# Layouts of the one-hot operands and expansion tiles that build the gather indices in the sparse second layer

A Trainium2 kernel in Tile, reviewed for correctness before it was run.

## The reference

~~~python
import numpy as np
import jax
import jax.numpy as jnp
def _softmax(x, axis=-1):
    return jax.nn.softmax(x, axis=axis)
def _gelu(x):
    return jax.nn.gelu(x, approximate=True)
def _silu(x):
    return jax.nn.silu(x)
def _sigmoid(x):
    return jax.nn.sigmoid(x)
def _layernorm(x, axis=-1, eps=1e-5):
    m = jnp.mean(x, axis=axis, keepdims=True)
    v = jnp.var(x, axis=axis, keepdims=True)
    return (x - m) / jnp.sqrt(v + eps)
def _scatter_add(tgt, idx, src, axis=0):
    return tgt.at[idx].add(src)
def _segment_sum(src, seg, n):
    return jax.ops.segment_sum(src, seg, n)
kernel_name = 'mk_adj_resnorm_d2_adj_256_42c066'
def setup_inputs(seed: int = 0):
    np.random.seed(seed)
    _w = jnp.asarray
    def _rec_inputs():
        import jax
        import jax.numpy as jnp
        _gk = jax.random.key(seed)
        x = 7.22e-05 + 1 * jax.random.normal(jax.random.fold_in(_gk, 1), (16, 1024, 256), jnp.float32)
        _w = (1.0 + jnp.arange(1024, dtype=jnp.float32)) ** -0.5
        _w = _w / _w.mean()
        _pij = jnp.clip(0.00390625 * _w[:, None] * _w[None, :], 0.0, 1.0)
        _a = jax.random.uniform(jax.random.fold_in(_gk, 2), (16, 1024, 1024)) < _pij
        _af = _a.astype(jnp.float32)
        adj = _af
        return x, adj
    x, adj = _rec_inputs()
    def _L0_gnn_setup():
        import jax, jax.numpy as jnp
        import numpy as np
        EPS = 1e-05
        ALPHA = 0.2
        def _bn(x, gamma, beta):
            red = tuple(range(x.ndim - 1))
            mean = jnp.mean(x, axis=red, keepdims=True)
            var = jnp.mean(jnp.square(x - mean), axis=red, keepdims=True)
            return (x - mean) * jax.lax.rsqrt(var + EPS) * gamma + beta
        key = jax.random.key(seed)
        ks = jax.random.split(key, 5)
        B, N, Fin, Fout = (32, 1024, 256, 256)
        h = jax.random.normal(ks[0], (B, N, Fin), dtype=jnp.float32)
        adj = (jax.random.uniform(ks[1], (B, N, N), dtype=jnp.float32) > 0.9).astype(jnp.float32)
        W = jax.random.normal(ks[2], (Fout, Fin), dtype=jnp.float32) * (1.0 / np.sqrt(Fin))
        a1 = jax.random.normal(ks[3], (Fout,), dtype=jnp.float32) * 0.1
        a2 = jax.random.normal(ks[4], (Fout,), dtype=jnp.float32) * 0.1
        return {'h': h, 'adj': adj, 'W': W, 'a1': a1, 'a2': a2, 'g1': jnp.ones((N,), jnp.float32), 'b1': jnp.zeros((N,), jnp.float32), 'g2': jnp.ones((N,), jnp.float32), 'b2': jnp.zeros((N,), jnp.float32), 'g3': jnp.ones((Fout,), jnp.float32), 'b3': jnp.zeros((Fout,), jnp.float32)}
    _L0_gnn_all = _L0_gnn_setup()
    _L0_gnn_in = {k: v for k, v in _L0_gnn_all.items() if k in ('W', 'a1', 'a2', 'g1', 'b1', 'g2', 'b2', 'g3', 'b3', )}
    del _L0_gnn_all
    def _L1_gnn_setup():
        import jax, jax.numpy as jnp
        import numpy as np
        B, N, F = (2, 2048, 256)
        OUT = 256
        H = 4
        NEG_SLOPE = 0.2
        key = jax.random.key(seed)
        ks = jax.random.split(key, 10)
        inputs = jax.random.normal(ks[0], (B, N, F), dtype=jnp.float32)
        adj = jax.random.bernoulli(ks[1], 0.02, (B, N, N)).astype(jnp.float32)
        adj = jnp.maximum(adj, jnp.eye(N, dtype=jnp.float32)[None])
        adj_seq = jax.random.normal(ks[2], (B, N, N), dtype=jnp.float32)
        s = 1.0 / np.sqrt(F)
        W = jax.random.normal(ks[3], (H, F, OUT), dtype=jnp.float32) * s
        so = 1.0 / np.sqrt(OUT)
        w1 = jax.random.normal(ks[4], (H, OUT), dtype=jnp.float32) * so
        b1 = jnp.zeros((H,), dtype=jnp.float32)
        w2 = jax.random.normal(ks[5], (H, OUT), dtype=jnp.float32) * so
        b2 = jnp.zeros((H,), dtype=jnp.float32)
        alpha = jnp.full((H,), 0.5, dtype=jnp.float32)
        bias = jnp.zeros((H, OUT), dtype=jnp.float32)
        return {'inputs': inputs, 'adj': adj, 'adj_seq': adj_seq, 'W': W, 'w1': w1, 'b1': b1, 'w2': w2, 'b2': b2, 'alpha': alpha, 'bias': bias}
    _L1_gnn_all = _L1_gnn_setup()
    _L1_gnn_in = {k: v for k, v in _L1_gnn_all.items() if k in ('W', 'w1', 'b1', 'w2', 'b2', 'alpha', 'bias', )}
    del _L1_gnn_all
    return {
        "x": x,
        "adj": adj,
        "L0_gnn_W": _L0_gnn_in["W"],
        "L0_gnn_a1": _L0_gnn_in["a1"],
        "L0_gnn_a2": _L0_gnn_in["a2"],
        "L0_gnn_g1": _L0_gnn_in["g1"],
        "L0_gnn_b1": _L0_gnn_in["b1"],
        "L0_gnn_g2": _L0_gnn_in["g2"],
        "L0_gnn_b2": _L0_gnn_in["b2"],
        "L0_gnn_g3": _L0_gnn_in["g3"],
        "L0_gnn_b3": _L0_gnn_in["b3"],
        "L1_gnn_W": _L1_gnn_in["W"],
        "L1_gnn_w1": _L1_gnn_in["w1"],
        "L1_gnn_b1": _L1_gnn_in["b1"],
        "L1_gnn_w2": _L1_gnn_in["w2"],
        "L1_gnn_b2": _L1_gnn_in["b2"],
        "L1_gnn_alpha": _L1_gnn_in["alpha"],
        "L1_gnn_bias": _L1_gnn_in["bias"],
    }
def reference(x, adj, L0_gnn_W, L0_gnn_a1, L0_gnn_a2, L0_gnn_g1, L0_gnn_b1, L0_gnn_g2, L0_gnn_b2, L0_gnn_g3, L0_gnn_b3, L1_gnn_W, L1_gnn_w1, L1_gnn_b1, L1_gnn_w2, L1_gnn_b2, L1_gnn_alpha, L1_gnn_bias):
    import jax
    import jax.numpy as jnp
    def _L0_gnn_ref(h, adj, W, a1, a2, g1, b1, g2, b2, g3, b3):
        import jax, jax.numpy as jnp
        import numpy as np
        EPS = 1e-05
        ALPHA = 0.2
        def _bn(x, gamma, beta):
            red = tuple(range(x.ndim - 1))
            mean = jnp.mean(x, axis=red, keepdims=True)
            var = jnp.mean(jnp.square(x - mean), axis=red, keepdims=True)
            return (x - mean) * jax.lax.rsqrt(var + EPS) * gamma + beta
        Wh = jnp.einsum('bnf,of->bno', h, W)
        ei = Wh @ a1
        ej = Wh @ a2
        att = ei[:, :, None] + ej[:, None, :]
        att = _bn(att, g1, b1)
        att = jnp.where(att >= 0, att, ALPHA * att)
        att = _bn(att, g2, b2)
        att = jax.nn.softmax(att, axis=2)
        att = att * adj
        h_prime = jnp.einsum('bij,bjo->bio', att, Wh)
        h_prime = _bn(h_prime, g3, b3)
        return jax.nn.elu(h_prime)
    def _L1_gnn_ref(inputs, adj, adj_seq, W, w1, b1, w2, b2, alpha, bias):
        import jax, jax.numpy as jnp
        import numpy as np
        B, N, F = (2, 2048, 256)
        OUT = 256
        H = 4
        NEG_SLOPE = 0.2
        bias_mat = -1000000000.0 * (1.0 - adj)
        coefs_adj = jax.nn.softmax(adj_seq, axis=-1)
        def head(Wh, w1h, b1h, w2h, b2h, ah, bh):
            fts = jnp.einsum('bnf,fo->bno', inputs, Wh)
            f1 = fts @ w1h + b1h
            f2 = fts @ w2h + b2h
            logits = f1[:, :, None] + f2[:, None, :]
            coefs_logits = jax.nn.softmax(jax.nn.leaky_relu(logits, NEG_SLOPE) + bias_mat, axis=-1)
            coefs = ah * coefs_logits + (1.0 - ah) * coefs_adj
            vals = jnp.einsum('bnm,bmo->bno', coefs, fts) + bh
            return jax.nn.elu(vals + inputs)
        outs = jax.vmap(head)(W, w1, b1, w2, b2, alpha, bias)
        return jnp.mean(outs, axis=0)
    x = _layernorm(x + _L0_gnn_ref(x, adj, L0_gnn_W, L0_gnn_a1, L0_gnn_a2, L0_gnn_g1, L0_gnn_b1, L0_gnn_g2, L0_gnn_b2, L0_gnn_g3, L0_gnn_b3), axis=-1)
    x = _layernorm(x + _L1_gnn_ref(x, adj, adj, L1_gnn_W, L1_gnn_w1, L1_gnn_b1, L1_gnn_w2, L1_gnn_b2, L1_gnn_alpha, L1_gnn_bias), axis=-1)
    return x
~~~

## The kernel before

This version passed the check below.

Parts that the change does not touch are left out, as marked.

~~~python
from contextlib import ExitStack
import concourse.bass as bass
import concourse.tile as tile
from concourse import mybir
from concourse.masks import make_identity
from concourse._compat import with_exitstack
F32 = mybir.dt.float32
BF16 = mybir.dt.bfloat16
F32R = mybir.dt.float32r
FP16 = mybir.dt.float16
I32 = mybir.dt.int32
U32 = mybir.dt.uint32
AF = mybir.ActivationFunctionType
ALU = mybir.AluOpType
AX = mybir.AxisListType
PSUM = bass.MemoryType.PSUM
P = 128
EPS = 1e-5
SLOPE = 0.2
E1 = 1.718281828459045
TINY = 1.0e-30
@with_exitstack
# ... lines 23 to 44 left out
):
    nc = tc.nc
    B, N, F = x.shape
    H = W.shape[0]
    K = N // P
    C = F // P
    HALF = 512
    NH = N // HALF
    KH = HALF // P
    cpool = ctx.enter_context(tc.tile_pool(name="cpool", bufs=1))
    dpool = ctx.enter_context(tc.tile_pool(name="dpool", bufs=1, space=bass.MemoryType.DRAM))
    ident = cpool.tile([P, P], F32, name="ident")
    make_identity(nc, ident)
    mhalf = cpool.tile([P, 1], F32, name="mhalf")
    nc.vector.memset(mhalf, -0.5)
    vecs = cpool.tile([P, P], F32, name="vecs")
    s3 = cpool.tile([P, C], F32, name="s3")
    t3 = cpool.tile([P, C], F32, name="t3")
    h_dram = [dpool.tile([P, C, N], F32, name=f"h_dram_{b}") for b in range(B)]
    wh_dram = [dpool.tile([P, K, F], F32, name=f"wh_dram_{b}") for b in range(B)]
    th_dram = dpool.tile([B, N], F32, name="th_dram")
    ec_dram = dpool.tile([B, N], F32, name="ec_dram")
    u_dram = [dpool.tile([N // P, H, 125], F32, name=f"u_dram_{b}") for b in range(B)]
    v_dram = [dpool.tile([H, N // P, 3], F32, name=f"v_dram_{b}") for b in range(B)]
    a_dram = [dpool.tile([H, N], F32, name=f"a_dram_{b}") for b in range(B)]
    adj16 = [dpool.tile([N, N], BF16, name=f"adj16_{b}") for b in range(B)]
    class Casts:
        def __init__(self):
            self.n = 0
            self.mark = cpool.tile([1, 1], F32, name="mark")
# ... lines 75 to 91 left out
    QB, NB = 25, 5
    NQ = K * NB + 1
    LEVELS = [1] * (NQ - 1) + [3]
    LO = 2
    WB = F1 + 2 * H
    XW = WB + NQ
    FAINT = 1.0e-20
    xe_dram = [dpool.tile([N + 2, XW], F32, name=f"xe_dram_{i}") for i in range(2)]
    ones16 = cpool.tile([P, P], BF16, name="ones16")
    nc.vector.memset(ones16, 1.0)
    tri16 = cpool.tile([P, P], BF16, name="tri16")
# ... lines 103 to 106 left out
    far16 = cpool.tile([P, P], BF16, name="far16")
    nc.vector.tensor_scalar(far16, ident, 2048.0, None, ALU.mult)
    caps = cpool.tile([P, NQ], F32, name="caps")
    most = cpool.tile([P, NQ], F32, name="most")
# ... lines 111 to 113 left out
    with tc.tile_pool(name="ipool", bufs=1) as ipool:
        zero = ipool.tile([1, XW], F32, name="zero")
# ... lines 116 to 118 left out
    def mask(pool, b, nm):
        mt = pool.tile([P, K, N], BF16, tag="mt", name=f"{nm}_{b}")
# ... lines 121 to 125 left out
    W1s = cpool.tile([P, C, H, F], F32, name="W1s")
    bias1 = cpool.tile([P, H, F], F32, name="bias1")
    fb_bc = cpool.tile([P, 2 * H], F32, name="fb_bc")
    al_bc = cpool.tile([P, H], F32, name="al_bc")
    om_bc = cpool.tile([P, H], F32, name="om_bc")
    neg1 = cpool.tile([P, 1], F32, name="neg1")
    WW = cpool.tile([P, C, 2 * H], F32, name="WW")
    xs1 = cpool.tile([P, K, B, 2 * H], F32, name="xs1")
    xw_dram = dpool.tile([N, B * 2 * H], F32, name="xw_dram")
    ones = cpool.tile([P, P], F32, name="ones")
    nc.vector.memset(ones, 1.0)
    ones_r = cpool.tile([P, P], F32R, name="ones_r")
    nc.scalar.copy(ones_r, ones)
    XB = 5
    def load1w(wp):
        wbc = wp.tile([P, 2, H, F], F32, tag="x", name="wbc", bufs=XB)
# ... lines 142 to 149 left out
    def vectors1(wp, wbc):
        for fc in range(C):
            for s in range(2):
                for h in range(H):
                    prod = wp.tile([P, F], F32, tag="prod", name=f"wprod_{fc}_{s}_{h}", bufs=2)
# ... lines 155 to 158 left out
    def centred1(wp, wps):
        pc = wps.tile([P, 2 * H], F32, tag="aps", name="pc")
        for fc in range(C):
            nc.tensor.matmul(pc, ones, WW[:, fc, :], start=(fc == 0), stop=(fc == C - 1))
        mc = wp.tile([P, 2 * H], F32, name="mc")
# ... lines 164 to 167 left out
    def shifted1():
        for lo, hi in ((1, 113), (113, P)):
            nc.sync.dma_start(W1s[lo:hi, 0], W[:, lo - 1 : hi - 1, :].rearrange("h p o -> p h o"))
        nc.sync.dma_start(W1s[:, 1], W[:, P - 1 : F - 1, :].rearrange("h p o -> p h o"))
    TW = P + 2 * H
    QR = (H + 1) * QB
    IW = cpool.tile([P, C, TW], F32, name="IW")
    MX = cpool.tile([P, H, QB], F32, name="MX")
    ibits = cpool.tile([P, QB], I32, name="ibits")
    every = cpool.tile([P, 1], I32, name="every")
    add16 = cpool.tile([P, K, NB + 1], BF16, name="add16")
    cols = cpool.tile([P, K, NQ], FP16, name="cols")
    in8 = cpool.tile([P, 8], F32, name="in8")
    in8h = cpool.tile([P, 8], FP16, name="in8h")
    in16h = cpool.tile([P, 16], FP16, name="in16h")
    far = cpool.tile([P, 24], FP16, name="far")
    spare = cpool.tile([P, 8, 8], F32, name="spare")
    low = cpool.tile([P, K, 48], FP16, name="low")
    act = cpool.tile([P, K + 1, NQ], BF16, name="act")
    lanes = cpool.tile([P, 16, 8], FP16, name="lanes")
    xr = [cpool.tile([1, XW], F32, name=f"xr_{i}") for i in range(2)]
    wt0 = cpool.tile([P, K, NQ], F32, name="wt0")
    wl0 = cpool.tile([P, 2, K], F32, name="wl0")
    t31 = cpool.tile([P, C], F32, name="t31")
    def constants1(wp):
        wl = wp.tile([P, H, F], F32, tag="el", name="wl", bufs=2)
# ... lines 194 to 200 left out
        MY = wp.tile([P, H, QB], F32, name="MY")
# ... lines 202 to 211 left out
        bits = wp.tile([P, QB], F32, name="bits")
# ... lines 213 to 217 left out
        add = wp.tile([P, K, NB + 1], F32, name="add")
        pick = wp.tile([P, NB, QB], F32, name="pick")
# ... lines 220 to 227 left out
        rest = wp.tile([P, 3], F32, name="rest1")
        nc.vector.tensor_copy(rest[:, 0:LO], ident[:, 0:LO])
        nc.vector.tensor_copy(rest[:, LO:3], ident[:, P - 1 : P])
        last = wp.tile([P, K, 3], F32, name="last")
# ... lines 232 to 234 left out
        )
        nc.vector.tensor_reduce(add[:, :, NB], last, AX.X, ALU.add)
        nc.vector.tensor_copy(add16, add)
        yield
        jj = wp.tile([P, K, NQ], I32, name="jj")
        nc.gpsimd.iota(jj, pattern=[[P, K], [0, NQ]], base=-N, channel_multiplier=1)
        nc.vector.tensor_copy(cols, jj)
        nc.vector.tensor_reduce(in8, ident.rearrange("p (r q) -> p q r", q=8), AX.X, ALU.add)
        nc.vector.tensor_copy(in8h, in8)
        in16 = wp.tile([P, 16], F32, name="in16")
        nc.vector.tensor_reduce(in16, ident.rearrange("p (r q) -> p r q", q=8), AX.X, ALU.add)
        nc.vector.tensor_copy(in16h, in16)
        for i in range(24):
            nc.vector.memset(far[:, i : i + 1], float(2048 + 16 * i))
        yield
        nc.vector.memset(spare, float(N))
        nc.vector.memset(spare[0:1, 0:NB, :], float(N + 1))
        nc.vector.memset(spare[0:1, NB, 0:1], float(N + 1))
        nc.vector.memset(low, 99.0)
        nc.vector.memset(act, 0.0)
        for i in range(16):
            nc.vector.memset(lanes[:, i], float(i))
        yield
        for i in range(2):
            nc.vector.memset(xr[i][:, 0:1], float(N) / E1)
            nc.vector.memset(xr[i][:, F : F1 + H], 0.0)
            nc.vector.memset(xr[i][:, F1 + H : WB], FAINT)
# ... lines 262 to 299 left out
    with ExitStack() as l0:
        mpool = l0.enter_context(tc.tile_pool(name="mpool", bufs=3))
        spool = l0.enter_context(tc.tile_pool(name="spool", bufs=1))
        qpool = l0.enter_context(tc.tile_pool(name="qpool", bufs=1))
        eT = spool.tile([P, B, K, 2], F32, name="eT")
        ec = spool.tile([P, B, K], F32, name="ec")
        s1 = spool.tile([P, K], F32, name="s1")
        c1 = spool.tile([P, K, B], F32, name="c1")
        u2 = spool.tile([P, K], F32, name="u2")
        v2 = spool.tile([P, K], F32, name="v2")
        def small(pool, name, shape):
            return pool.tile([P, *shape], F32, name=name)
        F2 = F + 2
        FX = F2 + 2 * H
        epool = l0.enter_context(tc.tile_pool(name="epool", bufs=1))
        wh, ebs, mts = {}, {}, {}
        LATE = 6
        ORDER = list(range(2, B)) + [0, 1]
        xw = spool.tile([P, K, B, 2 * H], F32, name="xw")
        WX = spool.tile([P, C, FX], F32, name="WX")
        ORDERED = {
# ... lines 321 to 323 left out
        def load(b):
            wh[b] = epool.tile([P, K, F], F32, tag="wh", name=f"wh_{b}", bufs=2)
            nc.sync.dma_start(wh[b], wh_dram[b])
        def queries(b):
            ebs[b] = epool.tile([P, N], F32, tag="eb", name=f"eb_{b}", bufs=2)
            nc.sync.dma_start(ebs[b], ec_dram[b].partition_broadcast(P))
        def room():
            held = {}
            late = ORDER[B - LATE :]
            for n, of in enumerate((0, 2)):
                t = mpool.tile([P, K, N], BF16, tag="mt", name=f"held_m{n}")
# ... lines 335 to 339 left out
            for n in range(2):
                t = wh[n] = epool.tile([P, K, F], F32, tag="wh", name=f"wh_{n}", bufs=2)
# ... lines 342 to 348 left out
        with tc.tile_pool(name="apool", bufs=1) as apool, tc.tile_pool(
            name="aps", bufs=2, space=PSUM
        ) as aps, tc.tile_pool(name="aps_w", bufs=4, space=PSUM) as aps_w, tc.manual_schedule(
            engines=ORDERED
        ):
            made = constants1(apool)
            OC = FX - F
            CASTS = {9: 0, 10: 1, 11: 2, 12: 2, 13: 2, 14: 0, 15: 0}
            KK = 2
            xin, xTs, wxs, pxs, pes, els = {}, {}, {}, {}, {}, {}
            def load_x(b):
                xin[b] = apool.tile([P, K, F], F32, tag="x", name=f"x0_{b}", bufs=XB)
                nc.sync.dma_start(xin[b], x[b].rearrange("(k p) f -> p k f", p=P))
            rows = [apool.tile([P, P], F32, name=f"rows_{i}") for i in range(2)]
# ... lines 363 to 375 left out
            NA = col["a2"][1]
            w0 = apool.tile([P, C, F], F32, name="w0")
# ... lines 378 to 382 left out
            def turn(b, kk):
                px = pxs[b, kk] = aps.tile([P, KK, C, P], F32, tag="px", name=f"px0_{b}_{kk}")
# ... lines 385 to 393 left out
                else:
                    xT = apool.tile([P, KK, C, P], F32, tag="xT", name=f"xT0_{b}_{kk}", bufs=3)
                xTs[b, kk] = xT
                nc.scalar.copy(xT, px)
            def product(b, kk):
                if b in held:
                    return
                if kk == 0:
                    wxs[b] = apool.tile([P, K, FX], F32, tag="wx", name=f"wx_{b}", bufs=3)
                for k in range(KK):
                    n = kk * KK + k
                    pw = aps_w.tile([P, FX], F32, tag="w", name=f"pw0_{b}_{n}")
# ... lines 406 to 411 left out
            def logits(b, hf):
                ps = aps_w.tile([OC, HALF], F32, tag="w", name=f"pl0_{b}_{hf}")
# ... lines 414 to 418 left out
                if hf == 0:
                    els[b] = apool.tile([OC, N], F32, tag="el", name=f"el_{b}", bufs=2)
                nc.vector.tensor_copy(els[b][:, hf * HALF : (hf + 1) * HALF], ps)
            def turned_logits(b):
                pe = pes[b] = aps.tile([P, K, OC], F32, tag="aps", name=f"pe_{b}")
# ... lines 424 to 450 left out
            pv = aps.tile([P, P], F32, tag="aps", name="pv_0")
# ... lines 452 to 454 left out
            for fc in range(C):
                pt = aps.tile([P, F + 2], F32, tag="aps", name=f"pw_{fc}")
# ... lines 457 to 474 left out
            KN = K // KK
            items = [(b, kk) for b in ORDER for kk in range(KN)]
            for n, (b, kk) in enumerate(items):
# ... lines 478 to 488 left out
                if n == 5:
                    pv = aps.tile([P, P], F32, tag="aps", name="pv_1")
# ... lines 491 to 497 left out
        with tc.tile_pool(name="bpool", bufs=1) as bpool, tc.tile_pool(
            name="bps", bufs=2, space=PSUM
        ) as bps, tc.tile_pool(name="bps_t", bufs=2, space=PSUM) as bps_t, tc.tile_pool(
            name="bps_w", bufs=4, space=PSUM
        ) as bps_w, tc.manual_schedule(engines=ORDERED):
            class Late:
                def __init__(self):
                    self.n = 0
                def make(self, count, shared):
                    for _ in range(count):
# ... lines 508 to 510 left out
                        pw = bps_w.tile([P, F], F32, tag="w", name=f"pw0_{b}_{k}")
# ... lines 512 to 525 left out
            def column_sums(name, src):
                ps = bps.tile([P, B, K], F32, tag="s", name=f"p{name}")
# ... lines 528 to 535 left out
            def to_rows(dst, src, nm):
                ps = bps.tile([B * K, P], F32, tag="s", name=f"prow_{nm}")
                nc.tensor.transpose(ps, src, ident)
                rows_sb = qpool.tile([B * K, P], F32, name=f"rows_{nm}")
                nc.scalar.copy(rows_sb, ps)
                nc.scalar.dma_start(dst.rearrange("b (k p) -> (b k) p", p=P), rows_sb)
            def theta_rows(b):
                t = bpool.tile([P, N], F32, tag="th", name=f"th_{b}", bufs=8)
                for hf in range(NH):
                    ps = bps.tile([P, HALF], F32, tag="s", name=f"pth_{b}_{hf}")
# ... lines 546 to 590 left out
            KV = 5
            powers = qpool.tile([P, B, K, 8], BF16, name="powers")
# ... lines 593 to 616 left out
            NT = 4
# ... lines 618 to 622 left out
            def load_th(b, queue):
                ths[b] = bpool.tile([P, N], F32, tag="th", name=f"th_{b}", bufs=8)
# ... lines 625 to 667 left out
            for b in range(B):
                th = ths[b]
                ds = []
                for it in range(K):
                    d = bpool.tile([P, N], BF16, tag="d", name=f"d_{b}_{it}", bufs=2 * K)
# ... lines 673 to 702 left out
                pt = pts[b] = bps_t.tile([P, K, 8], F32, tag="t", name=f"pt2_{b}")
# ... lines 704 to 711 left out
        with tc.tile_pool(name="wk", bufs=1) as wk, tc.tile_pool(
            name="ps_a", bufs=6, space=PSUM
        ) as ps_a, tc.tile_pool(name="ps_s", bufs=2, space=PSUM) as ps_s, tc.manual_schedule(
            engines=ORDERED
        ):
            mn3 = wk.tile([P, B * NH, C], F32, name="mn3")
            sq3 = wk.tile([P, B * NH, C], F32, name="sq3")
            EM = 8
            ems, es, sm, rd, hb, pds, rcs, sq = ({} for _ in range(8))
            def affine(t):
                if t < B * K:
                    b, k = divmod(t, K)
                    e = es[b, k] = wk.tile([P, N], F32, tag="e", name=f"e_{b}_{k}", bufs=4)
# ... lines 725 to 738 left out
            def masked(b, k):
                em = wk.tile([P, N], F32, tag="em", name=f"em_{b}_{k}", bufs=EM)
                nc.vector.tensor_tensor(em, es[b, k], mts[b][:, k, :], ALU.mult)
                ems[b, k] = em
            def summed(b, k):
                if k == 1:
                    sm[b] = wk.tile([P, N], F32, tag="sm", name=f"sm_{b}", bufs=2)
# ... lines 746 to 748 left out
            def divisors(b):
                pds[b] = ps_s.tile([P, K], F32, tag="s", name=f"pd_{b}")
# ... lines 751 to 755 left out
            def inverted(b):
                rcs[b] = wk.tile([P, K], F32, tag="rc", name=f"rc_{b}", bufs=2)
                nc.vector.reciprocal(rcs[b], pds[b])
            def spread(b):
                rd[b] = wk.tile([P, NH, K, P // 2], F32, tag="rd", name=f"rd_{b}", bufs=2)
                for hf in range(NH):
                    ps = ps_s.tile([P, HALF], F32, tag="s", name=f"prd_{b}_{hf}")
# ... lines 763 to 770 left out
            def aggregate(b, hf, k):
                for oc in range(C):
                    if k == 0:
                        acc[b, hf, oc] = ps_a.tile([P, K, P // 2], F32, tag="a", name=f"pa_{b}_{hf}_{oc}")
# ... lines 775 to 781 left out
            def store(b, hf):
                if hf == 0:
                    hb[b] = wk.tile([P, C, N], F32, tag="hb", name=f"hb_{b}", bufs=2)
                part = hb[b].rearrange("p c (k q) -> p c k q", k=K)[:, :, :, hf * P // 2 : (hf + 1) * P // 2]
                n = b * NH + hf
                sums3 = wk.tile([P, C], F32, tag="sums3", name=f"sums3_{b}_{hf}", bufs=2)
# ... lines 788 to 795 left out
            def squares(b, hf):
                part = hb[b].rearrange("p c (k q) -> p c k q", k=K)[:, :, :, hf * P // 2 : (hf + 1) * P // 2]
                n = b * NH + hf
                for oc in range(C):
                    dist = wk.tile([P, K, P // 2], BF16, tag="dist", name=f"dist_{b}_{hf}_{oc}", bufs=2)
# ... lines 801 to 841 left out
            for b in range(B):
                for k in range(K):
# ... lines 844 to 846 left out
                    if k == 0:
# ... lines 848 to 850 left out
                        elif b + 2 == B:
                            rw = mpool.tile([P, K, N], BF16, tag="mt", name="rw_0")
# ... lines 853 to 881 left out
            for hf in range(NH):
                pcs.append(ps_s.tile([P, K, KH, NB + 1], F32, tag="s", name=f"pc_0_{hf}"))
# ... lines 884 to 889 left out
            mv3 = wk.tile([P, C, 2], F32, name="mv3")
            var3 = wk.tile([P, C], F32, name="var3")
# ... lines 892 to 906 left out
    def dense(arm):
# ... lines 908 to 911 left out
        mpool = arm.enter_context(tc.tile_pool(name="mpool", bufs=2))
        xpool = arm.enter_context(tc.tile_pool(name="xpool", bufs=2))
        h2pool = arm.enter_context(tc.tile_pool(name="h2pool", bufs=1))
        def load1(b):
            xt = xpool.tile([P, K, F], F32, tag="x", name=f"x2_{b}")
            nc.sync.dma_start(xt, x[b].rearrange("(k p) f -> p k f", p=P))
            xw = xpool.tile([P, K, 2 * H], F32, tag="xw", name=f"xw2_{b}")
# ... lines 919 to 922 left out
        pk = arm.enter_context(tc.tile_pool(name="pk", bufs=1))
        ps_u = arm.enter_context(tc.tile_pool(name="ps_u", bufs=3, space=PSUM))
        ps_g = arm.enter_context(tc.tile_pool(name="ps_g", bufs=1, space=PSUM))
        ps_v = arm.enter_context(tc.tile_pool(name="ps_v", bufs=1, space=PSUM))
        ps_f = arm.enter_context(tc.tile_pool(name="ps_f", bufs=1, space=PSUM))
        ps_s = arm.enter_context(tc.tile_pool(name="ps_s", bufs=2, space=PSUM))
        class Graph:
# ... lines 930 to 933 left out
            def load(self):
                b = self.b
                self.x, self.xw = load1(b)
                self.h = h2pool.tile([P, C, N], F32, tag="hn", name=f"hn2_{b}")
                self.mt = mask(mpool, b, "mt2")
                self.mv = pk.tile([P, K, 2], F32, tag="mv", name=f"mv_{b}", bufs=2)
            def elu(self, oc):
                hv = self.h[:, oc, :]
                hp = h2pool.tile([P, N], F32, tag="h", name=f"h2_{self.b}_{oc}")
# ... lines 943 to 947 left out
                m = pk.tile([P, N], F32, tag="hm", name=f"hm_{self.b}_{oc}", bufs=1)
# ... lines 949 to 955 left out
            def share(self, k):
                if k == 0:
                    self.pf = ps_f.tile([P, K, 2 * H], F32, tag="f", name=f"pf_{self.b}")
# ... lines 959 to 963 left out
            def residual(self, k):
                nm = f"{self.b}_{k}"
                pz = ps_s.tile([P, F], F32, tag="s", name=f"pz_{nm}")
# ... lines 967 to 972 left out
                st = pk.tile([P, 6], F32, tag="lst", name=f"lst_{nm}", bufs=4)
                nc.vector.bn_stats(st, xk)
                nc.vector.bn_aggr(self.mv[:, k, :], st)
            def norm(self):
                self.rs = pk.tile([P, 3, K], F32, tag="rs", name=f"rs_{self.b}", bufs=2)
# ... lines 978 to 987 left out
            def factors(self):
                b = self.b
                self.f = pk.tile([P, K, 2 * H], F32, tag="f", name=f"f_{b}", bufs=2)
# ... lines 991 to 997 left out
                self.ce = pk.tile([P, 3, K, H], F32, tag="ce", name=f"ce_{b}", bufs=2)
# ... lines 999 to 1004 left out
            def split(self, k):
                if k == 0:
                    self.xs = pk.tile([P, K, 2, F2], F32R, tag="xs", name=f"xs_{self.b}", bufs=1)
# ... lines 1008 to 1013 left out
            def total(self):
                b = self.b
                t = pk.tile([P, 4, F], F32, tag="hm", name=f"t_{b}", bufs=1)
# ... lines 1017 to 1019 left out
                px = ps_s.tile([P, F], F32, tag="s", name=f"pX_{b}")
                nc.tensor.matmul(px, ones, t[:, 0], start=True, stop=True)
                self.X = pk.tile([P, F], F32, tag="X", name=f"X_{b}", bufs=2)
                nc.scalar.copy(self.X, px)
                self.deg = pk.tile([P, K], F32, tag="deg", name=f"deg_{b}", bufs=2)
            def mask(self, it):
                self.mr[it] = pk.tile([P, K, P], F32R, tag="mr", name=f"mr_{self.b}_{it}", bufs=2)
                nc.gpsimd.dma_start(self.mr[it], self.mt[:, :, it * P : (it + 1) * P])
            def neighbours(self, it):
                b = self.b
                pm = ps_s.tile([P, F2], F32, tag="s", name=f"pm_{b}_{it}")
# ... lines 1031 to 1038 left out
                if it % 2 == 0:
                    self.S[it // 2] = pk.tile([P, 2, F], F32, tag="S", name=f"S_{b}_{it}", bufs=6)
# ... lines 1041 to 1044 left out
            def shares(self):
                b = self.b
                r = pk.tile([P, 2, K], F32, tag="r", name=f"r_{b}", bufs=2)
# ... lines 1048 to 1050 left out
                q = pk.tile([P, K, H], F32, tag="q", name=f"q_{b}", bufs=2)
# ... lines 1052 to 1062 left out
            def spread(self):
                e = pk.tile([P, H, K], F32, tag="e", name=f"e_{self.b}", bufs=2)
# ... lines 1065 to 1067 left out
                pb = ps_s.tile([H * K, P], F32, tag="s", name=f"pA_{self.b}")
                nc.tensor.transpose(pb, e.rearrange("p h k -> p (h k)"), ident)
                ar = pk.tile([H * K, P], F32, tag="ar", name=f"ar_{self.b}", bufs=2)
                nc.scalar.copy(ar, pb)
                nc.sync.dma_start(a_dram[self.b].rearrange("h (k p) -> (h k) p", p=P), ar)
            def rows(self, h):
                self.A[h] = pk.tile([P, N], F32, tag="A", name=f"A_{self.b}_{h}", bufs=2)
                nc.sync.dma_start(self.A[h], a_dram[self.b][h].partition_broadcast(P))
            def values(self, h, k):
                if k == 0:
                    self.g[h] = pk.tile([P, K, F1], F32, tag="g", name=f"g_{self.b}_{h}", bufs=2)
                    nc.vector.tensor_copy(self.g[h][:, :, F], self.ce[:, 1, :, h])
                nc.scalar.mul(self.g[h][:, k, 0:F], self.x[:, k, :], self.ce[:, 2, k, h : h + 1])
            def weights(self, h, hf, k):
                w = pk.tile([P, HALF], F32, tag="w", name=f"w_{self.b}_{h}_{hf}_{k}", bufs=2 * K)
# ... lines 1083 to 1088 left out
        class Slot:
# ... lines 1090 to 1093 left out
            def gather(self, ks):
                if ks[0] == 0:
                    self.pu = ps_u.tile([P, F1], F32, tag="u", name=f"pu_{self.nm}")
# ... lines 1097 to 1102 left out
            def mix(self):
                g, h, it, nm = self.g, self.h, self.it, self.nm
                s = pk.tile([P, F], F32, tag="s", name=f"s_{nm}", bufs=2)
                nc.scalar.mul(s, g.S[it // 2][:, it % 2], g.q[:, it, h : h + 1])
                z = pk.tile([P, 1], F32, tag="z", name=f"z_{nm}", bufs=3)
# ... lines 1108 to 1111 left out
            def turn(self):
                pt = ps_g.tile([P, C, P], F32, tag="t", name=f"pt_{self.nm}")
                for fc in range(C):
                    nc.tensor.transpose(pt[:, fc, :], self.s[:, fc * P : (fc + 1) * P], ident)
                self.sT = pk.tile([P, C, P], F32, tag="sT", name=f"sT_{self.nm}", bufs=3)
# ... lines 1117 to 1123 left out
        def epilogue(g, h, pair, pv):
            nm = f"{g.b}_{h}_{pair}"
            xp = g.x[:, 2 * pair : 2 * pair + 2, :]
            v = pk.tile([P, 2, F], F32, tag="v", name=f"v_{nm}", bufs=1)
# ... lines 1128 to 1131 left out
            m = pk.tile([P, 2, F], F32, tag="m", name=f"m_{nm}", bufs=1)
            nc.scalar.activation(m, v, AF.Exp, bias=neg1, scale=1.0)
            if h == 0:
                g.acc[pair] = pk.tile([P, 2, F], F32, tag="acc", name=f"acc_{nm}", bufs=4)
# ... lines 1136 to 1143 left out
            st = pk.tile([P, 2, 6], F32, tag="ost", name=f"ost_{nm}", bufs=2)
            mv = pk.tile([P, 2, 2], F32, tag="omv", name=f"omv_{nm}", bufs=2)
# ... lines 1146 to 1148 left out
            rs = pk.tile([P, 3, 2], F32, tag="ors", name=f"ors_{nm}", bufs=2)
# ... lines 1150 to 1160 left out
        NS = H * K
# ... lines 1162 to 1202 left out
        for u, (g, h, hf) in enumerate(units):
# ... lines 1204 to 1208 left out
            for t in range(KH):
# ... lines 1210 to 1215 left out
                if last is not None:
                    if last.it % 2 == 0:
                        pv = ps_v.tile([P, 2, F], F32, tag="v", name=f"pv_{last.nm}")
# ... lines 1219 to 1236 left out
    with ExitStack() as l1:
        xpool = l1.enter_context(tc.tile_pool(name="x1pool", bufs=3))
        hpool = l1.enter_context(tc.tile_pool(name="hpool", bufs=1))
        pk = l1.enter_context(tc.tile_pool(name="pk", bufs=1))
        ps_u = l1.enter_context(tc.tile_pool(name="ps_u", bufs=3, space=PSUM))
        ps_t = l1.enter_context(tc.tile_pool(name="ps_t", bufs=1, space=PSUM))
        ps_v = l1.enter_context(tc.tile_pool(name="ps_v", bufs=2, space=PSUM))
        ps_s = l1.enter_context(tc.tile_pool(name="ps_s", bufs=2, space=PSUM))
        class Lists:
# ... lines 1246 to 1249 left out
            def load_rows(self, hf):
                self.rw[hf] = pk.tile([P, KH, N], BF16, tag="rw", name=f"rw_{self.b}_{hf}", bufs=2)
# ... lines 1252 to 1254 left out
            def words(self, hf):
                self.pc = ps_s.tile([P, K, KH, NB + 1], F32, tag="s", name=f"pc_{self.b}_{hf}")
                words_of(self.pc, self.rw[hf], hf)
            def worded(self, hf):
                if hf == 0:
                    self.wt = pk.tile([P, K, NQ], F32, tag="wd", name=f"wd_{self.b}", bufs=2)
                    self.wd = self.wt.bitcast(I32)
                    self.wl = pk.tile([P, 2, K], F32, tag="wl", name=f"wl_{self.b}", bufs=2)
# ... lines 1263 to 1266 left out
            def places(self):
                self.pp = pp = ps_s.tile([P, K + 1, NQ], F32, tag="s", name=f"pp_{self.b}")
# ... lines 1269 to 1276 left out
            def placed(self):
                b, pp = self.b, self.pp
                nc.vector.tensor_tensor(most, most, pp[:, K, :], ALU.max)
                pi = pk.tile([P, K, NQ], I32, tag="pi", name=f"pi_{b}", bufs=1)
                nc.vector.tensor_copy(pi, pp[:, 0:K, :])
                nc.vector.tensor_scalar(pi, pi, 15, None, ALU.bitwise_and)
                self.hi = pk.tile([P, K, NQ], FP16, tag="hi", name=f"hi_{b}", bufs=1)
                nc.vector.tensor_tensor(self.hi, pp[:, 0:K, :], pi, ALU.subtract)
                nc.vector.tensor_copy(low[:, :, 0:NQ], pi)
            def low(self, part):
                hf = part // 2
                if part == 0:
                    self.B = {}
                if part % 2 == 0:
                    self.B[hf] = pk.tile([P, KH * 6, 16, 8], FP16, tag="rw", name=f"B_{self.b}_{hf}", bufs=2)
                k0 = 2 * (part % 2)
                nc.vector.tensor_tensor(
                    self.B[hf][:, 6 * k0 : 6 * k0 + 12],
                    low[:, 2 * part : 2 * part + 2].rearrange("p k (g q) -> p (k g) q", q=8)
                    .unsqueeze(2).to_broadcast([P, 12, 16, 8]),
                    lanes.unsqueeze(1).to_broadcast([P, 12, 16, 8]), ALU.is_equal,
                )
            def high(self, part):
                if part == 0:
                    self.A = pk.tile([P, 8, K, NQ - 1], FP16, tag="hA", name=f"hA_{self.b}", bufs=1)
                for i in range(4 * part, 4 * part + 4):
                    nc.vector.scalar_tensor_tensor(
                        self.A[:, i], self.hi[:, :, 0 : NQ - 1], float(2048 + 16 * i),
                        cols[:, :, 0 : NQ - 1], ALU.is_equal, ALU.mult,
                    )
            def higher(self):
                q = NQ - 1
                a2 = self.A2 = pk.tile([P, 24, K], FP16, tag="hA2", name=f"hA2_{self.b}", bufs=1)
                nc.vector.tensor_tensor(
                    a2, self.hi[:, :, q].unsqueeze(1).to_broadcast([P, 24, K]),
                    far.unsqueeze(2).to_broadcast([P, 24, K]), ALU.is_equal,
                )
                nc.vector.tensor_tensor(
                    a2, a2, cols[:, :, q].unsqueeze(1).to_broadcast([P, 24, K]), ALU.mult
                )
            def pick(self):
                po = self.po = ps_s.tile([P, 344], F32, tag="s", name=f"po_{self.b}")
                for g in range(NB + 1):
                    for k in range(K):
                        if g < NB:
                            out = po[:, 64 * g : 64 * (g + 1)]
                            mv = self.A[:, :, k, 8 * g : 8 * g + 8].rearrange("p a q -> p q a")
                        else:
                            out, mv = po[:, 320:344], self.A2[:, :, k]
                        nc.tensor.matmul(
                            out, self.B[k // KH][:, 6 * (k % KH) + g].rearrange("p r q -> p (r q)"), mv,
                            start=(k == 0), stop=(k == K - 1),
                        )
            def picked(self):
                b, po = self.b, self.po
                t = pk.tile([P, NB, 8, 8], F32, tag="hm", name=f"ptt_{b}", bufs=2)
                V = pk.tile([P, 8, 8], FP16, tag="V", name=f"V_{b}", bufs=1)
                nc.vector.tensor_tensor(
                    t, po[:, 0:320].rearrange("p (g q a) -> p g q a", g=NB, q=8),
                    in8.unsqueeze(1).unsqueeze(3).to_broadcast([P, NB, 8, 8]), ALU.mult,
                )
                with nc.allow_low_precision(reason="one whole number and zeros"):
                    nc.vector.tensor_reduce(
                        V[:, 0:NB], t.rearrange("p g q a -> p g a q"), AX.X, ALU.add
                    )
                nc.vector.tensor_scalar(
                    V[:, NB:8].rearrange("p g a -> p (g a)"), po[:, 320:344], in8[:, 0:1], None, ALU.mult
                )
                self.E = pk.tile([P, 8, 8, 16], FP16, tag="E", name=f"E_{b}", bufs=1)
                nc.vector.tensor_tensor(
                    self.E.rearrange("p g a r -> p (g a) r"),
                    V.rearrange("p g a -> p (g a)").unsqueeze(2).to_broadcast([P, 64, 16]),
                    in16h.unsqueeze(1).to_broadcast([P, 64, 16]), ALU.mult,
                )
            def order(self):
                self.pl = ps_s.tile([P, 8, 8], F32, tag="s", name=f"pl_{self.b}")
                for g in range(8):
                    nc.tensor.matmul(
                        self.pl[:, g], self.E[:, g].rearrange("p a r -> p (a r)"), in8h,
                        start=True, stop=True,
                    )
            def indices(self):
                self.ix = pk.tile([P, 64], U32, tag="ix", name=f"ix_{self.b}", bufs=2)
                nc.vector.tensor_tensor(
                    self.ix, self.pl.rearrange("p g q -> p (g q)"),
                    spare.rearrange("p g q -> p (g q)"), ALU.add,
                )
        def index(q, level):
            return q if q < NQ - 1 else NQ - 1 + 8 * level
        CHUNKS = {"l": [(NQ - 1, level) for level in range(LEVELS[-1])]}
        for u in range(K):
            CHUNKS[u] = [(NB * u + i, 0) for i in range(NB)]
        assert sum(len(c) for c in CHUNKS.values()) == sum(LEVELS)
        OF = {q: [] for q in range(NQ)}
# ... lines 1371 to 1373 left out
        class Chunk:
# ... lines 1375 to 1379 left out
            def fetch(self, i):
                g = self.g
                if i == 0:
                    self.xc = pk.tile(
# ... lines 1384 to 1391 left out
            def weigh(self):
# ... lines 1393 to 1398 left out
                mi = pk.tile([P, n, QB], I32, tag="mi" + self.big, name=f"mi_{self.nm}", bufs=2)
# ... lines 1400 to 1403 left out
                w = self.w = pk.tile(
# ... lines 1405 to 1407 left out
                A = g.A[self.u]
# ... lines 1409 to 1426 left out
        class Graph:
# ... lines 1428 to 1432 left out
            def load_h(self):
                b = self.b
                self.h = hpool.tile([P, C, N], F32, tag="h", name=f"h_{b}")
                nc.sync.dma_start(self.h, h_dram[b])
            def load_x(self):
                b = self.b
                self.xf = xpool.tile([P, K, WB], F32, tag="x", name=f"x1_{b}")
# ... lines 1440 to 1442 left out
            def rows(self, u):
                if u == K:
                    self.A[u] = pk.tile([P, H, 3 * K], F32, tag="Al", name=f"A_{self.b}_l", bufs=2)
# ... lines 1446 to 1448 left out
                else:
                    self.A[u] = pk.tile([P, H, NB * QB], F32, tag="A", name=f"A_{self.b}_{u}", bufs=3)
                    nc.sync.dma_start(self.A[u], u_dram[self.b][u].partition_broadcast(P))
            def exps(self, oc, hf):
                hv = self.h[:, oc, hf * HALF : (hf + 1) * HALF]
                m = self.m[oc, hf] = pk.tile([P, HALF], F32, tag="hm", name=f"hm_{self.b}_{oc}_{hf}", bufs=2)
# ... lines 1455 to 1463 left out
            def turn(self, k):
                pz = self.pz[k] = ps_s.tile([P, C, TW], F32, tag="s", name=f"pz_{self.b}_{k}")
# ... lines 1466 to 1470 left out
            def residual(self, k):
                if k == 0:
                    self.fs = pk.tile([P, K, C, 2 * H], F32, tag="fs", name=f"fs_{self.b}", bufs=2)
                    self.mv = pk.tile([P, 2, K], F32, tag="mv", name=f"mv_{self.b}", bufs=2)
# ... lines 1475 to 1485 left out
            def squares(self, hf):
                for k in range(hf * KH, (hf + 1) * KH):
                    d = pk.tile([P, F], BF16, tag="d", name=f"d_{self.b}_{k}", bufs=1)
# ... lines 1489 to 1492 left out
            def spans(self):
                self.rs = pk.tile([P, 3, K], F32, tag="rs", name=f"rs_{self.b}", bufs=2)
# ... lines 1495 to 1507 left out
            def factors(self):
                b = self.b
                self.f = pk.tile([P, K, 2 * H], F32, tag="f", name=f"f_{b}", bufs=2)
# ... lines 1511 to 1518 left out
            def raised(self):
# ... lines 1520 to 1522 left out
                self.e = pk.tile([P, K, H], F32, tag="e", name=f"e_{b}", bufs=2)
                nc.scalar.activation(self.e, self.f[:, :, 0:H], AF.Exp, scale=1.0 - SLOPE)
                self.e2 = pk.tile([P, H, K], F32, tag="e2", name=f"e2_{b}", bufs=2)
# ... lines 1526 to 1532 left out
            def halve(self, part):
                if part == 0:
                    self.xs = pk.tile([P, 4, F], F32, tag="xs", name=f"xs_{self.b}", bufs=1)
# ... lines 1536 to 1539 left out
            def total(self):
                px = self.px = ps_s.tile([1, F], F32, tag="s", name=f"pX_{self.b}")
# ... lines 1542 to 1547 left out
            def spread(self):
                self.pb = ps_s.tile([K * H, 2, P], F32, tag="s", name=f"pA_{self.b}")
                nc.tensor.transpose(self.pb[:, 0], self.e.rearrange("p k h -> p (k h)"), ident)
                nc.tensor.transpose(self.pb[:, 1], self.e2.rearrange("p h k -> p (h k)"), ident)
            def spreaded(self):
                n = NB * QB
                self.ar = pk.tile([K * H, P], F32, tag="ar", name=f"ar_{self.b}", bufs=2)
# ... lines 1555 to 1571 left out
            def gather_last(self):
                self.pu = ps_s.tile([P, F], F32, tag="s", name=f"pul_{self.b}")
                self.gather(self.pu, NQ - 1)
            def gathered(self):
                z = pk.tile([P, 1], F32, tag="zl", name=f"zl_{self.b}", bufs=2)
                nc.vector.reciprocal(z[0:QR], self.pu[0:QR, 0:1])
                self.s = pk.tile([P, F], F32, tag="sl", name=f"sl_{self.b}", bufs=1)
                nc.vector.tensor_scalar(self.s[0:QR], self.pu[0:QR, 0:F], z[0:QR], None, ALU.mult)
            def turn_last(self):
                self.pt = ps_s.tile([P, C, H, QB], F32, tag="s", name=f"ptl_{self.b}")
# ... lines 1582 to 1587 left out
            def turned_last(self):
                self.sl = pk.tile([P, C, H, QB], F32, tag="sTl", name=f"sTl_{self.b}", bufs=2)
                nc.scalar.copy(self.sl, self.pt)
        HP = 2
        class Unit:
# ... lines 1593 to 1597 left out
            def gather(self, n):
# ... lines 1599 to 1601 left out
                if new:
                    pu = ps_u.tile([P, 2, F], F32, tag="u", name=f"pu_{self.nm}_{new[0]}")
# ... lines 1604 to 1607 left out
            def invert(self):
                f = self.first
                if self.hp == 0:
                    f.z = pk.tile([P, NB], F32, tag="z", name=f"z_{self.nm}", bufs=3)
                for i, n in ((0, 2), (2, 1)) if self.hp == 0 else ((3, 2),):
                    nc.vector.reciprocal(f.z[0:QR, i : i + n], f.pu[i, "sums"][0:QR, 0:n])
            def norm(self):
                f = self.first
                if self.hp == 0:
                    f.s = pk.tile([P, NB, F], F32, tag="s", name=f"s_{self.nm}", bufs=2)
                for i in self.blocks():
                    nc.scalar.mul(f.s[0:QR, i], f.pu[i][0:QR, 0:F], f.z[0:QR, i : i + 1])
            def turn(self):
                self.pt = ps_t.tile([P, H, QB, NB], F32, tag="t", name=f"pt_{self.nm}")
# ... lines 1622 to 1627 left out
            def turned(self):
                f, u = self.first, self.it
                if self.hp == 0:
                    f.sT = pk.tile([P, C, H, P], F32, tag="sT", name=f"sT_{self.nm}", bufs=2)
# ... lines 1632 to 1639 left out
            def linear(self):
                self.pv = ps_v.tile([P, HP, F], F32, tag="v", name=f"pv_{self.nm}")
# ... lines 1642 to 1648 left out
            def add(self):
                self.v2 = pk.tile([P, HP, F], F32, tag="v", name=f"v_{self.nm}", bufs=3)
# ... lines 1651 to 1653 left out
            def exps(self):
                self.m = pk.tile([P, HP, F], F32, tag="m", name=f"m_{self.nm}", bufs=2)
                nc.scalar.activation(self.m, self.v2, AF.Exp, bias=neg1, scale=1.0)
            def sum(self):
                g, it, nm, v = self.g, self.it, self.nm, self.v2
                if self.hp == 0:
                    g.acc = pk.tile([P, HP, F], F32, tag="acc", name=f"acc_{nm}", bufs=2)
# ... lines 1661 to 1664 left out
                o = self.o = pk.tile([P, F], F32, tag="o", name=f"o_{nm}", bufs=4)
                nc.vector.scalar_tensor_tensor(o, g.x[:, it, 0:F], float(H), v[:, 0], ALU.mult, ALU.add)
                self.mv = pk.tile([P, 2], F32, tag="omv", name=f"omv_{nm}", bufs=5)
# ... lines 1668 to 1676 left out
            def squares(self):
                if self.hp == 1:
                    d = pk.tile([P, F], BF16, tag="d", name=f"do_{self.nm}", bufs=1)
# ... lines 1680 to 1683 left out
            def span(self):
                if self.hp == 1:
                    self.rs = pk.tile([P, 3], F32, tag="ors", name=f"ors_{self.nm}", bufs=4)
# ... lines 1687 to 1703 left out
        NU = K * (H // HP)
        EARLY = 30
        AT = {
# ... lines 1707 to 1726 left out
        FETCH = {u: (2 * u - 6,) * 3 + (2 * u - 5,) * 2 for u in range(K)}
        FETCH['l'] = (-7,) * 3
        WEIGH = {u: 2 * u - 2 for u in range(1, K)}
# ... lines 1730 to 1824 left out
    over = cpool.tile([P, NQ], F32, name="over")
    nc.vector.tensor_tensor(over, most, caps, ALU.is_gt)
    flag = cpool.tile([P, 1], I32, name="flag")
# ... lines 1828 to 1833 left out
_INS = [
# ... lines 1835 to 1839 left out
_OUTS = [((16, 1024, 256), "float32")]
def kernel(**inputs):
# ... lines 1842 to 1848 left out
    for name in _INS:
        a = _np.ascontiguousarray(inputs[name])
        arrays[f"in_{name}_dram"] = a
        args.append(
            nc.dram_tensor(
# ... lines 1854 to 1856 left out
    for i, (shape, dtype) in enumerate(_OUTS):
        dt = _mybir.dt.from_np(_np.dtype(dtype))
        args.append(nc.dram_tensor(f"out_{i}_dram", shape, dt, kind="ExternalOutput").ap())
# ... lines 1860 to 1865 left out
~~~

## The change

The second layer turns each query's active nodes into gather indices with two small fp16 matmul passes over one-hot tiles. The change stores the high-digit tiles `A` and `A2` so that each matmul's moving operand is one contiguous run. It puts the query lane innermost in `po` and `t`, and the high digit innermost in `E`, so the vector operations that mask, reduce and expand also run over unit-stride data. `in16h` is stored already repeated eight times, so the expansion has no zero-stride innermost operand.

~~~diff
--- before.py
+++ after.py
@@ -178,9 +178,9 @@
     add16 = cpool.tile([P, K, NB + 1], BF16, name="add16")
     cols = cpool.tile([P, K, NQ], FP16, name="cols")
     in8 = cpool.tile([P, 8], F32, name="in8")
     in8h = cpool.tile([P, 8], FP16, name="in8h")
-    in16h = cpool.tile([P, 16], FP16, name="in16h")
+    in16h = cpool.tile([P, 16, 8], FP16, name="in16h")
     far = cpool.tile([P, 24], FP16, name="far")
     spare = cpool.tile([P, 8, 8], F32, name="spare")
     low = cpool.tile([P, K, 48], FP16, name="low")
     act = cpool.tile([P, K + 1, NQ], BF16, name="act")
@@ -242,9 +242,9 @@
         nc.vector.tensor_reduce(in8, ident.rearrange("p (r q) -> p q r", q=8), AX.X, ALU.add)
         nc.vector.tensor_copy(in8h, in8)
         in16 = wp.tile([P, 16], F32, name="in16")
         nc.vector.tensor_reduce(in16, ident.rearrange("p (r q) -> p r q", q=8), AX.X, ALU.add)
-        nc.vector.tensor_copy(in16h, in16)
+        nc.vector.tensor_copy(in16h, in16.unsqueeze(2).to_broadcast([P, 16, 8]))
         for i in range(24):
             nc.vector.memset(far[:, i : i + 1], float(2048 + 16 * i))
         yield
         nc.vector.memset(spare, float(N))
@@ -1297,33 +1297,36 @@
                     lanes.unsqueeze(1).to_broadcast([P, 12, 16, 8]), ALU.is_equal,
                 )
             def high(self, part):
                 if part == 0:
-                    self.A = pk.tile([P, 8, K, NQ - 1], FP16, tag="hA", name=f"hA_{self.b}", bufs=1)
+                    self.A = pk.tile([P, K, NB, 8, 8], FP16, tag="hA", name=f"hA_{self.b}", bufs=1)
                 for i in range(4 * part, 4 * part + 4):
                     nc.vector.scalar_tensor_tensor(
-                        self.A[:, i], self.hi[:, :, 0 : NQ - 1], float(2048 + 16 * i),
-                        cols[:, :, 0 : NQ - 1], ALU.is_equal, ALU.mult,
+                        self.A[:, :, :, i, :],
+                        self.hi[:, :, 0 : NQ - 1].rearrange("p k (g q) -> p k g q", q=8),
+                        float(2048 + 16 * i),
+                        cols[:, :, 0 : NQ - 1].rearrange("p k (g q) -> p k g q", q=8),
+                        ALU.is_equal, ALU.mult,
                     )
             def higher(self):
                 q = NQ - 1
-                a2 = self.A2 = pk.tile([P, 24, K], FP16, tag="hA2", name=f"hA2_{self.b}", bufs=1)
+                a2 = self.A2 = pk.tile([P, K, 24], FP16, tag="hA2", name=f"hA2_{self.b}", bufs=1)
                 nc.vector.tensor_tensor(
-                    a2, self.hi[:, :, q].unsqueeze(1).to_broadcast([P, 24, K]),
-                    far.unsqueeze(2).to_broadcast([P, 24, K]), ALU.is_equal,
+                    a2, self.hi[:, :, q].unsqueeze(2).to_broadcast([P, K, 24]),
+                    far.unsqueeze(1).to_broadcast([P, K, 24]), ALU.is_equal,
                 )
                 nc.vector.tensor_tensor(
-                    a2, a2, cols[:, :, q].unsqueeze(1).to_broadcast([P, 24, K]), ALU.mult
+                    a2, a2, cols[:, :, q].unsqueeze(2).to_broadcast([P, K, 24]), ALU.mult
                 )
             def pick(self):
                 po = self.po = ps_s.tile([P, 344], F32, tag="s", name=f"po_{self.b}")
                 for g in range(NB + 1):
                     for k in range(K):
                         if g < NB:
                             out = po[:, 64 * g : 64 * (g + 1)]
-                            mv = self.A[:, :, k, 8 * g : 8 * g + 8].rearrange("p a q -> p q a")
+                            mv = self.A[:, k, g].rearrange("p a q -> p (a q)")
                         else:
-                            out, mv = po[:, 320:344], self.A2[:, :, k]
+                            out, mv = po[:, 320:344], self.A2[:, k]
                         nc.tensor.matmul(
                             out, self.B[k // KH][:, 6 * (k % KH) + g].rearrange("p r q -> p (r q)"), mv,
                             start=(k == 0), stop=(k == K - 1),
                         )
@@ -1331,29 +1334,29 @@
                 b, po = self.b, self.po
                 t = pk.tile([P, NB, 8, 8], F32, tag="hm", name=f"ptt_{b}", bufs=2)
                 V = pk.tile([P, 8, 8], FP16, tag="V", name=f"V_{b}", bufs=1)
                 nc.vector.tensor_tensor(
-                    t, po[:, 0:320].rearrange("p (g q a) -> p g q a", g=NB, q=8),
-                    in8.unsqueeze(1).unsqueeze(3).to_broadcast([P, NB, 8, 8]), ALU.mult,
+                    t.rearrange("p g a q -> p (g a) q"),
+                    po[:, 0:320].rearrange("p (m q) -> p m q", q=8),
+                    in8.unsqueeze(1).to_broadcast([P, 8 * NB, 8]), ALU.mult,
                 )
                 with nc.allow_low_precision(reason="one whole number and zeros"):
                     nc.vector.tensor_reduce(
-                        V[:, 0:NB], t.rearrange("p g q a -> p g a q"), AX.X, ALU.add
+                        V[:, 0:NB], t, AX.X, ALU.add
                     )
                 nc.vector.tensor_scalar(
                     V[:, NB:8].rearrange("p g a -> p (g a)"), po[:, 320:344], in8[:, 0:1], None, ALU.mult
                 )
-                self.E = pk.tile([P, 8, 8, 16], FP16, tag="E", name=f"E_{b}", bufs=1)
+                self.E = pk.tile([P, 8, 16, 8], FP16, tag="E", name=f"E_{b}", bufs=1)
                 nc.vector.tensor_tensor(
-                    self.E.rearrange("p g a r -> p (g a) r"),
-                    V.rearrange("p g a -> p (g a)").unsqueeze(2).to_broadcast([P, 64, 16]),
-                    in16h.unsqueeze(1).to_broadcast([P, 64, 16]), ALU.mult,
+                    self.E, V.unsqueeze(2).to_broadcast([P, 8, 16, 8]),
+                    in16h.unsqueeze(1).to_broadcast([P, 8, 16, 8]), ALU.mult,
                 )
             def order(self):
                 self.pl = ps_s.tile([P, 8, 8], F32, tag="s", name=f"pl_{self.b}")
                 for g in range(8):
                     nc.tensor.matmul(
-                        self.pl[:, g], self.E[:, g].rearrange("p a r -> p (a r)"), in8h,
+                        self.pl[:, g], self.E[:, g].rearrange("p r a -> p (r a)"), in8h,
                         start=True, stop=True,
                     )
             def indices(self):
                 self.ix = pk.tile([P, 64], U32, tag="ix", name=f"ix_{self.b}", bufs=2)
~~~

## The check

The check is the build for the chip, then a run in the instruction-level simulator with its race detector on. The run must end, and the outputs must be finite and agree with the reference within bounds. The ways it can end:

A. it passes
B. a data race: two accesses to the same memory (SBUF, PSUM or DRAM) that nothing orders, a PSUM bank conflict among them
C. a semaphore race: a wait that different increments can meet, or an increment or clear that is not ordered with a wait and can change what the wait sees
D. deadlock or hang: instructions wait on each other for ever, whether the build finds the cycle, the simulator stops, or the run times out
E. NaN or inf turns up in an output or on the way
F. wrong values: finite, but they differ from the reference by more than the check allows
G. a read of memory that was never written or still holds another tile's data, or an access out of bounds
H. the build refuses the kernel: no space, an operand or instruction that the hardware rules do not allow, or a check of the builder such as low-precision accumulation
I. the chip stops the program with an error

## The review, before the run

**Row order of the result (most consequential).** A place is `16*a + r`, with `a` tested against `2048 + 16*i` and `r` the low four bits.
- Before, `order` flattened `E` as `(a r)`, so output partition `m` was the place itself.
- Now it flattens `(r a)`, so place `16a + r` lands on partition `8r + a`. For example, place 17 (a=1, r=1) moves from partition 17 to partition 9.
- This is a bijection on 128 rows, so no index is lost or doubled.

Does any reader need the old order?
- `indices` adds `spare`, which is special only at partition 0: `spare[0:1, 0:NB, :]` and `spare[0:1, NB, 0:1]` hold `N + 1`. Place 0 has a=0, r=0 and still maps to partition 0. All other rows of `spare` hold `N`.
- Row N+1 therefore keeps its reserved slot in each query, and in level 0 of the last query.
- A fetched row has width `XW = WB + NQ`, so it carries its features, factors and mask words together. `self.A[u]` is loaded with `partition_broadcast(P)`, so it is the same on each partition.
- The gather matmul contracts over partitions, so only fp32 summation order can change. The fetch and weigh bodies are not fully shown. A fetch of fewer than P rows would break this, but nothing visible suggests one.

**First pass, `pick`.** The stationary operand is unchanged: row `m = 8r + q'`.
- The moving operand `self.A[:, k, g]` flattened `(a q)` gives column `64g + 8a + q`.
- `picked` reads it as `"p (m q) -> p m q"`, so `m = 8g + a`. It multiplies by `in8[p, q]`, which is 1 where `p % 8 == q`.
- `t` is declared `[P, NB, 8, 8]`, now g, a, q. `AX.X` sums q and yields `V[:, 0:NB]` as (g, a). This is consistent.

**Last query.** `A2` is `[P, K, 24]` and `self.A2[:, k]` is 24 contiguous columns into `po[:, 320:344]`. Those become `V[:, NB:8]` as level*8 + a. `index(q, level)` picks column 40 + 8*level, which is g = 5 + level and q = 0. The broadcasts of `hi` and `far` to `[P, K, 24]` are on the right axes.

**Expansion.** `E[p,g,r,a] = V[p,g,a] * in16h[p,r,a]`. The new `in16h` copies `in16[p,r]` over eight columns. Contracting with `in8h` leaves `V[(r,q), g, a]` at row `(r,a)`, column q.

**Uninitialised data.** `high` writes i = 0..7 over two parts, for all k, g and q, so all 2560 elements of `A` are written. `V` groups 0..4 come from the reduction and 5..7 from the scalar multiply. `E` is fully written.

**Numerics.** `cols` runs from -1024 to -1, and `hi` candidates are multiples of 16 up to 2416. All are exact in fp16. Each reduced sum has one nonzero term.

**Ordering, slots and PSUM.** Instruction counts, engines, tags and `bufs` are unchanged. `hA`, `hA2` and `E` keep their sizes of 5120, 384 and 2048 bytes. `po` still uses 1376 bytes of one bank, and each column group finishes its eight matmuls before the next `start`. Tile orders the strided writes of `A` before the matmul reads as before.

**Space.** `in16h` grows from 32 to 256 bytes per partition. This is the only growth and it is small, though the total is not visible.

**Operand rank (least trusted place).** `scalar_tensor_tensor` in `high` now takes three free dimensions, `[K, NB, 8]`, where it had two.
- The Trainium skill's DVE scalar-operand page says the three-pattern 3-D layout has no immediate, so an instruction with one may have fewer dimensions.
- Each operand does collapse to two dimensions. The output steps are 320 = 5*64, so (k g) merges to 40 steps of 64 by 8. The inputs merge to 8 steps of 41 by 40.
- A lowering that merges adjacent dimensions accepts it, while one that counts raw dimensions refuses it.
- The three-dimensional `tensor_tensor` for `E` has the same rank as the existing one for `B`.

Chances: A 0.80, B 0.01, C 0.01, D 0.01, E 0.01, F 0.04, G 0.02, H 0.09, I 0.01.

Forecast: A

## The result

The version passed the check. It also gave the right result on a Trainium2 chip.

## Which parts matter

Each of these was run through the same check:

- the change without its part at lines 246 to 1305 (from `nc.vector.tensor_copy(in16h, in16)`) of the kernel before: was refused by the build ("AssertionError: tensor_copy free size mismatch: AP[0] has 128 elements per partition, AP[1] has 16 elements per partition /   line 1861, in kernel: kernel_body(tc, *args) /   line 482, in kernel_body: finish(n // KN)")
- the change without its part at lines 1309 to 1315 (from `a2 = self.A2 = pk.tile([P, 24, K], FP16, tag="hA2", name=f"hA2_{self.b`) of the kernel before: was refused by the build ("AssertionError: matmul output free dimension mismatch: expected 8 (rhs free dimension), but got 24 /   line 1820, in kernel_body: stand(1, n) /   line 1804, in stand: step()")
- the change without its part at lines 1345 to 1355 (from `self.E = pk.tile([P, 8, 8, 16], FP16, tag="E", name=f"E_{b}", bufs=1)`) of the kernel before: was refused by the build ("ValueError: Cannot broadcast to fewer dimensions /   line 1810, in kernel_body: stand(0, n) /   line 1805, in stand: step()")

## Why

The run passed, and the reading below finds that every visible consumer of the changed tiles agrees with its producer, or differs only by a reordering of rows.

**The contraction in `pick`.** `self.A[:, k, g]` flattened `(a q)` puts high digit `a` and lane `q` at column 64g + 8a + q. `picked` reads it as `po[:, 0:320].rearrange("p (m q) -> p m q", q=8)` and masks with `in8.unsqueeze(1)`, so the mask meets `q`. `t` is then reduced over its last axis, also `q`.
- This is where a slip would get past the shape checks. Both axes have length 8, and `t` is `[P, NB, 8, 8]` before and after.
- Had the old multiply stayed, with its view `(g q a)` and its mask `in8.unsqueeze(1).unsqueeze(3)`, no shape would have differed, and the mask would have met `a`. The indices would have been taken from the wrong entries. That variant was not run, so how it would have ended, with wrong values or with an index out of bounds, is not known.

**The last query.** `self.A2[:, k]` must be 24 columns for `po[:, 320:344]`. The run without this part was refused: "matmul output free dimension mismatch: expected 8 (rhs free dimension), but got 24". The old `[P, 24, K]` tile gives eight columns under the new index, so the builder guards this seam.

**The expansion.** `in16h` is now `[P, 16, 8]`, and `E` is `[P, 8, 16, 8]`.
- With the old copy into the new `in16h`, the build stopped on "tensor_copy free size mismatch: AP[0] has 128 elements per partition, AP[1] has 16 elements per partition". That run stopped at the constant, so it says nothing about the new `high`, which lies in the same left-out part.
- Without the `E` part it stopped on "Cannot broadcast to fewer dimensions". The old expression asks for three dimensions from a four-dimensional view.

**The permuted rows.** `order` now flattens `(r a)`, so place 16a + r comes out on partition 8r + a instead of 16a + r. The map is one to one on 128 partitions, and place 0 stays on partition 0.
- That fixed point matters because `nc.vector.memset(spare[0:1, 0:NB, :], float(N + 1))` reserves partition 0. An order that moved place 0 would have added N + 1 to another place's entry and N to the reserved one.
- The other rows of `spare` all hold N, so they do not care which place they serve. The passing outputs indicate that the later fetch and weighing accept the order. Their bodies are partly left out, so this rests on the result. It also assumes that the sparse path made the outputs: the kernel has a `dense` arm and compares `most` with `caps`, and the lines that follow `flag` are left out.

**Rank in `high`.** `scalar_tensor_tensor` now gets three free dimensions, 8 by 5 by 8. The build accepted them. The run does not show whether they were encoded as three or merged to two first.

**Ordering and numbers.** The order in which the code writes the instructions, their engines, tags and `bufs` are unchanged. The race detector ran over the passing version and stopped nothing. The fp16 values are whole numbers: -1024 to -1 in `cols`, and multiples of 16 up to 2416 for the tests, all exact.

The three left-out runs show that none of those three parts can be left out alone. All failed in the build, so none tests a value. The new views of `po` and `t`, and the new views in `pick`, were not left out on their own.

## On a chip

The version also gave the right result on a Trainium2 chip, as the result above states, and that program holds the three-free-dimension `scalar_tensor_tensor` and the contiguous matmul operands. Whether the new layouts are faster is not settled, since no timing is shown. The cost of stepped or short-run operands rests on the Trainium skill's VectorE and memory pages, not on a measurement of this kernel.

## The review in hindsight

The forecast was right. The deciding step was following place 16a + r through `order` to partition 8r + a, then asking what depends on the old order. The answer, that `spare` singles out only partition 0 and place 0 stays there, settles the visible part of the one change that alters a result tile rather than its storage. The walk through `po` as `(m q)` with m = 8g + a closed the other silent danger.

The place trusted least was the rank of `scalar_tensor_tensor` in `high`, at 0.09 for a refusal. The build accepted it. The review worked out that every operand merges to two dimensions, but the merged shapes differ: 40 by 8 for the output and 8 by 40 for the inputs. It left open whether the lowering merges at all, and the run does not settle that either.

The claim that the order of gathered rows does not matter was argued from the broadcast of `self.A[u]` and the partition contraction, with a note that fetch and weigh are only partly visible. That was a fair limit to state.

## What to carry to other kernels

When a change swaps two axes of the same length, shape checks cannot catch a mismatch, so follow one element by its index through every producer and consumer. Where the swap permutes a result's rows, look for any row that is special by position and check that the permutation leaves it in place. In the three refused runs the builder caught a wrong free size (24 against 8, and 128 against 16) and a wrong rank. It compares sizes, so it does not see the order inside a merged axis: `(a r)` and `(r a)` are both 128 long here although the axes are 8 and 16. Follow merged axes as well as equal ones.
